# Rebalancing the opening row-normalisation phase and the last round's variance step across GpSimd, ScalarE, VectorE and the SP queue

A Trainium2 kernel in raw Bass, reviewed for correctness before it was run.

## The reference

~~~python
import numpy as np
import jax
import jax.numpy as jnp
def _softmax(x, axis=-1):
    return jax.nn.softmax(x, axis=axis)
def _gelu(x):
    return jax.nn.gelu(x, approximate=True)
def _silu(x):
    return jax.nn.silu(x)
def _sigmoid(x):
    return jax.nn.sigmoid(x)
def _layernorm(x, axis=-1, eps=1e-05):
    m = jnp.mean(x, axis=axis, keepdims=True)
    v = jnp.var(x, axis=axis, keepdims=True)
    return (x - m) / jnp.sqrt(v + eps)
def _scatter_add(tgt, idx, src, axis=0):
    return tgt.at[idx].add(src)
def _segment_sum(src, seg, n):
    return jax.ops.segment_sum(src, seg, n)
kernel_name = 'mk_gps_d1_gnn_r8_ff7e29'
def setup_inputs(seed: int=0):
    np.random.seed(seed)
    _w = jnp.asarray
    def _rec_inputs():
        import jax
        import jax.numpy as jnp
        _gk = jax.random.key(seed)
        x = -0.0002117 + 1 * jax.random.normal(jax.random.fold_in(_gk, 1), (12500, 256), jnp.float32)
        src = jax.random.randint(jax.random.fold_in(_gk, 2), (200000,), 0, 12500, jnp.int32)
        dst = jax.random.randint(jax.random.fold_in(_gk, 3), (200000,), 0, 12500, jnp.int32)
        _o = jnp.argsort(dst, stable=True)
        src = src[_o]
        dst = dst[_o]
        edge_weight = jax.random.uniform(jax.random.fold_in(_gk, 12), (200000,), jnp.float32, 0.0, 1)
        return (x, src, dst, edge_weight)
    x, src, dst, edge_weight = _rec_inputs()
    def _L0_gnn_setup():
        import jax, jax.numpy as jnp
        import numpy as np
        N_NODES = 12500
        key = jax.random.key(seed)
        k1, k2, k3, k4 = jax.random.split(key, 4)
        inp = jax.random.normal(k1, (12500, 256), dtype=jnp.float32)
        edge_index = jax.random.randint(k2, (2, 400000), 0, N_NODES, dtype=jnp.int64)
        edge_weight = jax.random.uniform(k3, (400000,), dtype=jnp.float32)
        fan_in, fan_out = (256, 256)
        limit = float(np.sqrt(6.0 / (fan_in + fan_out)))
        weight = jax.random.uniform(k4, (256, 256), dtype=jnp.float32, minval=-limit, maxval=limit)
        return {'input': inp, 'edge_index': edge_index, 'edge_weight': edge_weight, 'weight': weight}
    _L0_gnn_all = _L0_gnn_setup()
    _L0_gnn_in = {k: v for k, v in _L0_gnn_all.items() if k in ('weight',)}
    del _L0_gnn_all
    def _L0_mix_setup():
        import jax, jax.numpy as jnp
        import numpy as np
        import math
        EMBED = 256
        HEADS = 4
        HEAD_DIM = EMBED // HEADS
        OUT_DIM = 256
        LN_EPS = 1e-05
        def _qkv_init(key):
            spread = math.sqrt(3.0 / EMBED)
            gain, delta = (0.01, 0.01)
            w = jax.random.uniform(key, (EMBED, EMBED), minval=-spread, maxval=spread) * gain
            return w + delta * jnp.eye(EMBED, dtype=w.dtype)
        def _layer_norm(x, g, b):
            mu = jnp.mean(x, axis=-1, keepdims=True)
            var = jnp.mean(jnp.square(x - mu), axis=-1, keepdims=True)
            return (x - mu) * jax.lax.rsqrt(var + LN_EPS) * g + b
        def _split_heads(x, B, S):
            return x.reshape(B, S, HEADS, HEAD_DIM).transpose(0, 2, 1, 3)
        key = jax.random.key(seed)
        ks = jax.random.split(key, 6)
        seq = jax.random.normal(ks[0], (4, 1024, EMBED), dtype=jnp.float32)
        wq = _qkv_init(ks[1])
        wk = _qkv_init(ks[2])
        wv = _qkv_init(ks[3])
        bound = 1.0 / math.sqrt(EMBED)
        wo = jax.random.uniform(ks[4], (OUT_DIM, EMBED), minval=-bound, maxval=bound)
        bo = jax.random.uniform(ks[5], (OUT_DIM,), minval=-bound, maxval=bound)
        ln_k_g = jnp.ones((HEAD_DIM,), jnp.float32)
        ln_k_b = jnp.zeros((HEAD_DIM,), jnp.float32)
        ln_v_g = jnp.ones((HEAD_DIM,), jnp.float32)
        ln_v_b = jnp.zeros((HEAD_DIM,), jnp.float32)
        return {'seq': seq, 'wq': wq, 'wk': wk, 'wv': wv, 'wo': wo, 'bo': bo, 'ln_k_g': ln_k_g, 'ln_k_b': ln_k_b, 'ln_v_g': ln_v_g, 'ln_v_b': ln_v_b}
    _L0_mix_all = _L0_mix_setup()
    _L0_mix_in = {k: v for k, v in _L0_mix_all.items() if k in ('wq', 'wk', 'wv', 'wo', 'bo', 'ln_k_g', 'ln_k_b', 'ln_v_g', 'ln_v_b')}
    del _L0_mix_all
    def _L0_ffn_setup():
        import jax, jax.numpy as jnp
        import numpy as np
        C = 256
        EPS = 1e-05
        N_ITERS = 30
        def _layernorm(x, w, bias):
            mu = jnp.mean(x, axis=-1, keepdims=True)
            var = jnp.mean(jnp.square(x - mu), axis=-1, keepdims=True)
            return (x - mu) * jax.lax.rsqrt(var + EPS) * w + bias
        key = jax.random.key(seed)
        kx, kw, kb, klw, klb = jax.random.split(key, 5)
        x = jax.random.normal(kx, (8, 256, C), dtype=jnp.float32)
        bound = 1.0 / np.sqrt(C)
        W = jax.random.uniform(kw, (C, C), minval=-bound, maxval=bound, dtype=jnp.float32)
        b = jax.random.uniform(kb, (C,), minval=-bound, maxval=bound, dtype=jnp.float32)
        ln_w = jnp.ones((C,), dtype=jnp.float32)
        ln_b = jnp.zeros((C,), dtype=jnp.float32)
        return {'x': x, 'ln_w': ln_w, 'ln_b': ln_b, 'W': W, 'b': b}
    _L0_ffn_all = _L0_ffn_setup()
    _L0_ffn_in = {k: v for k, v in _L0_ffn_all.items() if k in ('ln_w', 'ln_b', 'W', 'b')}
    del _L0_ffn_all
    return {'x': x, 'src': src, 'dst': dst, 'edge_weight': edge_weight, 'L0_gnn_weight': _L0_gnn_in['weight'], 'L0_mix_wq': _L0_mix_in['wq'], 'L0_mix_wk': _L0_mix_in['wk'], 'L0_mix_wv': _L0_mix_in['wv'], 'L0_mix_wo': _L0_mix_in['wo'], 'L0_mix_bo': _L0_mix_in['bo'], 'L0_mix_ln_k_g': _L0_mix_in['ln_k_g'], 'L0_mix_ln_k_b': _L0_mix_in['ln_k_b'], 'L0_mix_ln_v_g': _L0_mix_in['ln_v_g'], 'L0_mix_ln_v_b': _L0_mix_in['ln_v_b'], 'L0_ffn_ln_w': _L0_ffn_in['ln_w'], 'L0_ffn_ln_b': _L0_ffn_in['ln_b'], 'L0_ffn_W': _L0_ffn_in['W'], 'L0_ffn_b': _L0_ffn_in['b']}
def reference(x, src, dst, edge_weight, L0_gnn_weight, L0_mix_wq, L0_mix_wk, L0_mix_wv, L0_mix_wo, L0_mix_bo, L0_mix_ln_k_g, L0_mix_ln_k_b, L0_mix_ln_v_g, L0_mix_ln_v_b, L0_ffn_ln_w, L0_ffn_ln_b, L0_ffn_W, L0_ffn_b):
    import jax
    import jax.numpy as jnp
    def _L0_gnn_ref(input, edge_index, edge_weight, weight):
        import jax, jax.numpy as jnp
        import numpy as np
        N_NODES = 12500
        support = input @ weight
        src, dst = (edge_index[0], edge_index[1])
        msgs = support[src] * edge_weight[:, None]
        agg = jax.ops.segment_sum(msgs, dst, num_segments=N_NODES)
        return jax.nn.relu(agg)
    def _L0_mix_ref(seq, wq, wk, wv, wo, bo, ln_k_g, ln_k_b, ln_v_g, ln_v_b):
        import jax, jax.numpy as jnp
        import numpy as np
        import math
        EMBED = 256
        HEADS = 4
        HEAD_DIM = EMBED // HEADS
        OUT_DIM = 256
        LN_EPS = 1e-05
        def _qkv_init(key):
            spread = math.sqrt(3.0 / EMBED)
            gain, delta = (0.01, 0.01)
            w = jax.random.uniform(key, (EMBED, EMBED), minval=-spread, maxval=spread) * gain
            return w + delta * jnp.eye(EMBED, dtype=w.dtype)
        def _layer_norm(x, g, b):
            mu = jnp.mean(x, axis=-1, keepdims=True)
            var = jnp.mean(jnp.square(x - mu), axis=-1, keepdims=True)
            return (x - mu) * jax.lax.rsqrt(var + LN_EPS) * g + b
        def _split_heads(x, B, S):
            return x.reshape(B, S, HEADS, HEAD_DIM).transpose(0, 2, 1, 3)
        B, S, _ = seq.shape
        q = _split_heads(seq @ wq.T, B, S)
        k = _split_heads(seq @ wk.T, B, S)
        v = _split_heads(seq @ wv.T, B, S)
        k = _layer_norm(k, ln_k_g, ln_k_b)
        v = _layer_norm(v, ln_v_g, ln_v_b)
        kv = jnp.einsum('bhsd,bhse->bhde', k, v) / S
        ga = jnp.einsum('bhsd,bhde->bhse', q, kv)
        ga = ga.transpose(0, 2, 1, 3).reshape(B, S, EMBED)
        return ga @ wo.T + bo
    def _L0_ffn_ref(x, ln_w, ln_b, W, b):
        import jax, jax.numpy as jnp
        import numpy as np
        C = 256
        EPS = 1e-05
        N_ITERS = 30
        def _layernorm(x, w, bias):
            mu = jnp.mean(x, axis=-1, keepdims=True)
            var = jnp.mean(jnp.square(x - mu), axis=-1, keepdims=True)
            return (x - mu) * jax.lax.rsqrt(var + EPS) * w + bias
        def step(h, _):
            h = h + 0.01 * jnp.tanh(h)
            h = h * jax.nn.sigmoid(h)
            h = _layernorm(h, ln_w, ln_b)
            h = jnp.einsum('bsc,dc->bsd', h, W) + b
            return (h, None)
        x, _ = jax.lax.scan(step, x, None, length=N_ITERS)
        return x
    edge_index = jnp.stack([src, dst])
    xn = _layernorm(x, axis=-1)
    x = x + _L0_gnn_ref(xn, edge_index, edge_weight, L0_gnn_weight) + _L0_mix_ref(xn[None], L0_mix_wq, L0_mix_wk, L0_mix_wv, L0_mix_wo, L0_mix_bo, L0_mix_ln_k_g, L0_mix_ln_k_b, L0_mix_ln_v_g, L0_mix_ln_v_b)[0]
    x = x + _L0_ffn_ref(_layernorm(x, axis=-1)[None], L0_ffn_ln_w, L0_ffn_ln_b, L0_ffn_W, L0_ffn_b)[0]
    return x
_drawn_inputs = setup_inputs
def setup_inputs(seed=0):
    import zlib
    import numpy as np
    out = dict(_drawn_inputs(seed))
    spreads = {'L0_mix_ln_k_g': (1.0, 0.6),
     'L0_mix_ln_k_b': (0.0, 0.8),
     'L0_mix_ln_v_g': (1.0, 0.6),
     'L0_mix_ln_v_b': (0.0, 0.8),
     'L0_ffn_ln_w': (1.0, 0.2),
     'L0_ffn_ln_b': (0.0, 0.1)}
    factors = {'L0_mix_wq': 8.0, 'L0_mix_wk': 8.0, 'L0_mix_wv': 8.0, 'L0_mix_wo': 8.0, 'L0_mix_bo': 4.023}
    for name, (base, spread) in spreads.items():
        noise = np.random.default_rng([zlib.crc32(name.encode()), seed]).standard_normal(out[name].shape)
        drawn = base * np.exp(spread * noise) if base else spread * noise
        out[name] = jnp.asarray(drawn.astype(out[name].dtype))
    for name, factor in factors.items():
        out[name] = (out[name] * factor).astype(out[name].dtype)
    return out
~~~

## The kernel before

This version passed the check below.

Parts that the change does not touch are left out, as marked.

~~~python
from contextlib import ExitStack
import concourse.bass as bass
from concourse import mybir
F32 = mybir.dt.float32
F32R = mybir.dt.float32r
I32 = mybir.dt.int32
ALU = mybir.AluOpType
ACT = mybir.ActivationFunctionType
AX_X = mybir.AxisListType.X
N, D, E = 12500, 256, 200000
HEADS, HD = 4, 64
STEPS = 30
EPS = 1e-5
R = 128
TILES = -(-N // R)
KC = 17
CAP = KC * 128
QUADS = 5
QT = 4
ROUND = QT * QUADS
ROUNDS = -(-TILES // ROUND)
SLOTS = 3 * QUADS
TRIPS = STEPS // 3
FIRST_ROUND = TILES - ROUND * (ROUNDS - 1)
EARLY_G = FIRST_ROUND + 2
EARLY_X = FIRST_ROUND
assert FIRST_ROUND % 2 == 0 and ROUND - QT < FIRST_ROUND <= ROUND
G_TRIPS = (TILES - EARLY_G) // 2
LAST_G = G_TRIPS // TRIPS
assert EARLY_G + 2 * G_TRIPS == TILES and LAST_G == ROUNDS - 2 and G_TRIPS == LAST_G * TRIPS + TRIPS - 1
A_ROWS = N // 128
A_DEEP = 4
A_GROUPS = A_ROWS // A_DEEP
A_RING = 8
A_KEPT = 4
A_REST = N - A_ROWS * 128
assert A_GROUPS * A_DEEP + 1 == A_ROWS and A_GROUPS % A_RING == 0 and 0 < A_REST <= 128
K_LOADS = A_GROUPS - A_KEPT
K_HELD = A_KEPT * A_DEEP
K_TILES = A_ROWS + 1
K_FIRST_LOADED = K_HELD + 2
assert K_FIRST_LOADED + K_LOADS * A_DEEP == K_TILES
UC = 125
BLOCKS, BLOCK = 125, 1600
def spread(n, steps):
# ... lines 46 to 49 left out
LEAD = 6
PER_STEP = 3
G_A = grouped((2, 3, 2, 2, 2, 2, 2, 2))
G_B = grouped((2, 3, 2, 3, 2, 3, 2))
A_FIRST, B_FIRST = 0, len(G_A)
HOT_LAG, MUL_LAG = 1, 2
A_TAIL, B_TAIL = 10, 2
assert B_FIRST + len(G_B) == SLOTS
MUL_EARLY = EARLY_G * KC - len(G_B[-1]) - len(G_B[-2])
HOT_EARLY = EARLY_G * KC - len(G_B[-1])
EARLY_STEPS = LEAD + -(-MUL_EARLY // PER_STEP) + 1
# ... lines 61 to 65 left out
def early_chunks(step, limit):
    return [divmod(i, KC) for i in range(max(0, (step - LEAD) * PER_STEP), min(limit, (step - LEAD + 1) * PER_STEP))]
def last_step(tile):
    return LEAD + (tile * KC + KC - 1) // PER_STEP
def tiles_at(step, lags):
    return [j for j in range(EARLY_G - 1) if last_step(j) + lags[last_step(j) >= K_TILES] == step]
COPY_LAG, TRANSPOSE_LAG, MULTIPLY_LAG, READ_LAG = (1, 0), (2, 1), (3, 1), (4, 2)
PAIRED = 16
UNCOVERED_GATHERS = 8
UNCOVERED_STEP = 1
SUMS_STEP = K_TILES
FOLD_STEP, MIX_STEP, MIX_SUM_STEP = SUMS_STEP + 2, SUMS_STEP + 3, SUMS_STEP + 4
assert last_step(PAIRED - 1) < MIX_STEP - 1
QUAD_STEP = (103, 104, 105, 106, 108)
QUAD_RSTD = (310, 313, 316, 319, 328)
NORM_LAG = (5, 5, 5, 5, 6)
START_STEP = 109
START_SHIFT, START_TRANSPOSE = 114, 116
START_RSTD = (330, 333, 336)
START_NORM = (337, 339)
FIND_AT, RANGES_AT = 5, 10
X_AT = (0, 6)
BY_ACT = {True: (0, 1, 2), False: (0, 1)}
BY_POOL = {True: (3,), False: (2, 3)}
BY_ACT_HALF, BY_POOL_HALF = (0,), (1,)
# ... lines 91 to 96 left out
def gathered(j, c):
# ... lines 98 to 100 left out
    return f"gathered_odd{k}", gathers_of(j) * 16 * len(range(k * PER_STEP, min(KC, (k + 1) * PER_STEP)))
def unit_tiles(n):
    return FIRST_ROUND % QT if n < TRIPS * SLOTS and n % QUADS == QUADS - 1 else QT
def quad_tiles(q):
# ... lines 105 to 107 left out
def build(nc, x, src, dst, ew, w_gnn, wq, wk_t, wv_t, wo_t, bo, gk, bk, gv, bv, ln_w, ln_b, wf_t, bf, out):
    xn_d = nc.dram_tensor("xn_d", [TILES * R, D], F32).ap()
    x1_d = nc.dram_tensor("x1_d", [TILES * R, D], F32).ap()
    gen_d = nc.dram_tensor("gen_d", [TILES * R + R, D], F32).ap()
# ... lines 112 to 116 left out
    with ctx:
        def sb(name, shape, dt=F32):
            return ctx.enter_context(nc.sbuf_tensor(name, shape, dt))
        made = {}
        def S(name):
            if name not in made:
                made[name] = ctx.enter_context(nc.semaphore(name))
# ... lines 124 to 210 left out
        def sb_first(name, shape, dt=F32):
            return first.enter_context(nc.sbuf_tensor(name, shape, dt))
# ... lines 213 to 218 left out
        T = sb("T", [128, ROUND, D])
# ... lines 220 to 235 left out
        a_x += [kept.enter_context(nc.sbuf_tensor(f"a_x{b}", [128, A_DEEP, D], F32)) for b in range(A_RING - A_KEPT, A_RING)]
        kept.close()
        plain = ExitStack()
        v_full = [plain.enter_context(nc.sbuf_tensor(f"v_full{b}", [128, 2, 4 * R], F32)) for b in range(2)]
# ... lines 240 to 243 left out
        TR = ctx.enter_context(nc.psum_tensor("TR", [128, 2, 512], F32))
        MM = [ctx.enter_context(nc.psum_tensor(f"MM{b}", [128, 2, 512], F32)) for b in range(2)]
        AGG = ctx.enter_context(nc.psum_tensor("AGG", [128, 512], F32))
        XB = ctx.enter_context(nc.psum_tensor("XB", [128, 512], F32))
        M_TR = [TR[:, 0, :], TR[:, 1, :]]
        K_TR = M_TR[0]
        K_MM = [MM[0][:, 0, :], MM[1][:, 0, :]]
        K_ACC = [MM[0][:, 1, :], MM[1][:, 1, :]]
# ... lines 252 to 259 left out
        def trips_of_f(eng, body):
            for r in range(ROUNDS):
                more = r < ROUNDS - 1
                for u in range(TRIPS):
                    end = u == TRIPS - 1
                    body(r * TRIPS + u, u % 2, r, u, end, more and not (end and r == LAST_G), more, not more and end)
        def k_rows(k):
            if k < K_HELD:
                return a_x[A_RING - A_KEPT + k // A_DEEP][:, k % A_DEEP, :]
            if k < K_FIRST_LOADED:
                return z_x[0:128 if k == K_HELD else A_REST, k - K_HELD, :]
            i = k - K_FIRST_LOADED
            return a_x[A_RING - A_KEPT + i // A_DEEP % A_KEPT][:, i % A_DEEP, :]
        def k_count(k):
            return A_REST if k == K_HELD + 1 else 128
        def inputs_loaded(j):
            return 16 * (QUADS + max(0, j - EARLY_X + 1))
        def messages(j):
            return TR[0:R, 1, 0:D] if j < PAIRED and j % 2 else AGG[0:R, 0:D]
        def xb_use(t, k):
            return t * 4 + (EARLY_G - 1 + k)
        @block.sync
        def _(sp):
            def a_load(g):
                b = g % A_RING
                sp.dma_start(a_x[b][:], deep(x, g * A_DEEP, A_DEEP)).then_inc(S(f"a_loaded{b}"), 16)
            for g in range(A_RING):
                a_load(g)
            sp.wait_ge(S("zeros_made"), 1)
            sp.dma_start(z_x[:, 0:1, :], deep(x, A_ROWS - 1, 1)).then_inc(S("z_loaded"), 16)
            sp.dma_start(z_x[0:A_REST, 1, :], x[A_ROWS * 128:N, :]).then_inc(S("z_loaded"), 16)
            for g in range(A_RING, A_GROUPS):
                sp.wait_ge(S(f"a_stored{g % A_RING}"), g // A_RING * 16)
                a_load(g)
            def g_load(j):
                e = j % 2
                if j >= 2:
                    for name, value in sorted({gathered(j - 2, c) for c in range(KC)}):
                        sp.wait_ge(S(name), value)
                    sp.wait_ge(S("edge_scalars_ready"), (j - 1) * 2)
                off = sp.value_load(off_row[0:1, j:j + 1], min_val=0, max_val=E - CAP)
                for t, a in ((src_cur, src), (dst_cur, dst), (w_cur, ew)):
                    sp.dma_start(t[e][:], a[bass.ds(off, CAP)].rearrange("(p k) -> p k", k=KC)).then_inc(S(f"edges_loaded{e}"), 16)
            def g_uncovered(j):
                sp.wait_ge(S("messages_copied"), j)
                row = sp.value_load(gen_row[0:1, j:j + 1], min_val=0, max_val=(TILES - 1) * R)
                sp.dma_start(g_u[0:R], gen_d[bass.ds(row, R), :]).then_inc(S("g_uncovered_loaded"), 16)
            def g_inputs(j, done):
                sp.wait_ge(S("g_done"), done)
                n = min(R, N - j * R)
                sp.dma_start(g_x[0:n], x[bass.ds(j * R, n), :]).then_inc(S("g_inputs_loaded"), 16)
            def x_load(i, use):
# ... lines 312 to 317 left out
            def out_store(r, q):
                sp.wait_ge(S("out_ready"), r * QUADS + (q + 1))
                first, tiles = first_tile(r) + QT * q, unit_tiles(r * TRIPS * SLOTS + q)
                whole = min(tiles, N // R - first)
                sp.dma_start(rows(out, first, whole), lane(x_cur, q, whole)).then_inc(S("out_stored"), 16)
                if whole < tiles:
# ... lines 324 to 332 left out
            with sp.Fori(0, n_u) as i:
                sp.wait_ge(S("u_added"), i * 16)
                sp.dma_start(u_src[0:UC], src[bass.ds(i * UC, UC)].unsqueeze(1)).then_inc(S("u_loaded"), 16)
                sp.dma_start(u_dst[0:UC], dst[bass.ds(i * UC, UC)].unsqueeze(1)).then_inc(S("u_loaded"), 16)
                sp.dma_start(u_w[0:UC], ew[bass.ds(i * UC, UC)].unsqueeze(1)).then_inc(S("u_loaded"), 16)
                sp.dma_start(u_row[0:UC, 0:UC], dst[bass.ds(i * UC, UC)].partition_broadcast(UC)).then_inc(S("u_loaded"), 16)
            sp.wait_ge(S("u_added"), n_u * 16)
            carry(sp)
            for b in range(A_RING):
                sp.wait_ge(S(f"a_stored{b}"), A_GROUPS // A_RING * 16)
            sp.wait_ge(S("z_stored"), 32)
            g_uncovered(0)
# ... lines 345 to 376 left out
            trips_of_f(sp, f_trip)
            sp.wait_ge(S("out_stored"), 16 * (QUADS * ROUNDS + 1))
        @block.gpsimd
        def _(pool):
            pool.memset(d_nxt[:], 1 << 20).then_inc(S("dst_next_filled"), 1)
            pool.memset(ident[:], 0.0).then_inc(S("pool_own"), 1)
            pool.memset(below[:], 0.0).then_inc(S("pool_own"), 1)
            pool.iota(iota_i[:], pattern=[[1, R]], base=0, channel_multiplier=0).then_inc(S("iotas_made"), 1)
            pool.iota(base_i[:], pattern=[[R, TILES]], base=0, channel_multiplier=0).then_inc(S("iotas_made"), 1)
            pool.iota(lane_i[:, 0:1], pattern=[[0, 1]], base=TILES * R, channel_multiplier=1).then_inc(S("iotas_made"), 1)
            pool.iota(lane_i[:, 1:3], pattern=[[R, 2]], base=0, channel_multiplier=R).then_inc(S("iotas_made"), 1)
            pool.wait_ge(S("pool_own"), 2)
            pool.affine_select(out=ident[:], in_=ident[:], compare_op=ALU.not_equal, fill=1.0, base=0,
                               pattern=[[-1, 128]], channel_multiplier=1).then_inc(S("masks_made"), 1)
            pool.affine_select(out=below[:], in_=below[:], compare_op=ALU.is_ge, fill=1.0, base=0,
                               pattern=[[1, R]], channel_multiplier=-1).then_inc(S("masks_made"), 1)
            def rstd(out_, var, n, after, value, done, p=R):
                pool.wait_ge(S(after), value)
                pool.tensor_tensor(out_, var, minus_half[0:p, 0:n], ALU.pow).then_inc(S(done), 1)
            for g in range(A_GROUPS):
                rstd(a_rs[g % A_RING][:], a_ve[g % A_RING][:], A_DEEP, "a_variance", g + 1, "a_rstd", 128)
                if g == FIND_AT:
                    pool.wait_ge(S("blocks_found"), 1)
                    for k in range(2):
                        pool.indirect_dma_start(d_row[k][0:TILES, :], None, dst_blocks,
                                                bass.IndirectOffsetOnAxis(ap=blk_i[0:TILES, k:k + 1], axis=0)).then_inc(S("blocks_gathered"), 16)
            rstd(z_rs[:], z_ve[:], 2, "a_variance", A_GROUPS + 1, "a_rstd", 128)
            def gather(j, c, freed):
                if c == 0:
                    pool.wait_ge(S(f"edges_loaded{j % 2}"), (j // 2 + 1) * 48)
                if freed is not None and gathered_earlier(j) >= 0:
                    pool.wait_ge(S("chunks_multiplied"), gathered_earlier(j) * KC + (freed + 1))
                pool.indirect_dma_start(gat[gathered_in(j)][c][:], None, xn_d,
                                        bass.IndirectOffsetOnAxis(ap=src_cur[j % 2][:, c:c + 1], axis=0)).then_inc(S(gathered(j, c)[0]), 16)
            def gather_uncovered():
                pool.wait_ge(S("offsets_ready"), 1)
                n_zero = pool.value_load(off_row[0:1, TILES + 1:TILES + 2], min_val=1, max_val=TILES // 2)
                n_u = pool.value_load(off_row[0:1, TILES:TILES + 1], min_val=1, max_val=E // UC)
                pool.wait_ge(S("zeroed"), n_zero * 16 + 16)
                carry(pool)
                with pool.Fori(0, n_u) as i:
                    pool.wait_ge(S("u_loaded"), i * 64 + 64)
# ... lines 419 to 429 left out
                pool.wait_ge(S("attention_copied"), i + 1)
                pool.tensor_tensor(x_1[0:R], x_r[0:R], g_out[e][0:R], ALU.add).then_inc(S("x_summed"), 1)
            def g_add_uncovered(j):
                pool.wait_ge(S("g_uncovered_loaded"), j * 16 + 16)
                pool.wait_ge(S("sums_copied"), j - (EARLY_G - 2))
                pool.tensor_tensor(g_agg[0:R], g_c[0:R], g_u[0:R], ALU.add).then_inc(S("messages_copied"), 1)
            def g_add_x(j, e):
                pool.wait_ge(S("g_inputs_loaded"), inputs_loaded(j))
                pool.wait_ge(S("relu_done"), j - (EARLY_G - 2))
                pool.wait_ge(S("x_summed"), j - EARLY_X - 1)
                pool.tensor_tensor(g_out[e][0:R], g_r[0:R], g_x[0:R], ALU.add).then_inc(S("g_done"), 1)
            def x_rstd(i):
                rstd(x_rs[0:R], x_ve[0:R], 1, "x_variance", i + 1, "x_rstd")
            def f_rstd(n, q):
                tiles = unit_tiles(n)
                rstd(rs[q][0:R, 0:tiles], ve[q][0:R, 0:tiles], tiles, "variance", n + 1, "rstd")
            def f_norm(n, q, tiles):
                pool.wait_ge(S("shifts"), n + 1)
                for t in tiles if unit_tiles(n) == QT else BY_POOL_HALF:
                    last = pool.tensor_scalar(T[0:R, q * QT + t, :], T[0:R, q * QT + t, :], rs[q][0:R, t:t + 1], sh[q][0:R, t:t + 1], ALU.mult, ALU.add)
                last.then_inc(S("normed_by_pool"), 1)
            for b in range(A_RING):
                pool.wait_ge(S(f"a_stored{b}"), A_GROUPS // A_RING * 16)
            pool.wait_ge(S("z_stored"), 32)
            for i in range(EARLY_G * KC):
                j, c = divmod(i, KC)
                if i == UNCOVERED_GATHERS:
                    gather_uncovered()
                gather(j, c, c)
                for q in range(QUADS):
                    if i == QUAD_RSTD[q]:
                        rstd(rs[q][0:R, 0:quad_tiles(q)], ve[q][0:R, 0:quad_tiles(q)], quad_tiles(q), "early_variance", q + 1, "early_rstd")
                for n in range(3):
                    if i == START_RSTD[n]:
# ... lines 464 to 467 left out
            def f_trip(t, h, r, u, end, g, xx, last):
                for s in range(SLOTS):
                    n = t * SLOTS + s
                    if g:
                        first_tile, second_tile = chunks_at(s, 0)
# ... lines 473 to 484 left out
                    for e in range(2):
                        if xx and s == X_AT[e] + 2:
                            x_sum(t * 2 + e, e)
                        if xx and s == X_AT[e] + 4:
                            x_rstd(t * 2 + e)
                    if not (last and s + 2 >= SLOTS):
                        f_norm(n + 2, (s + 2) % QUADS, BY_POOL[xx])
                    if not (last and s + 3 >= SLOTS):
                        f_rstd(n + 3, (s + 3) % QUADS)
            trips_of_f(pool, f_trip)
        @block.scalar
        def _(act):
            for p, e in ((0, 112), (112, BLOCKS)):
                act.dma_start(d_blk[p:e, :], dst_blocks[p:e]).then_inc(S("dst_loaded"), 16)
            act.wait_ge(S("dst_next_filled"), 1)
            dst_shifted = dst[1:1 + (BLOCKS - 1) * BLOCK].rearrange("(b k) -> b k", k=BLOCK)
            for p, e in ((0, 112), (112, BLOCKS - 1)):
                act.dma_start(d_nxt[p:e, :], dst_shifted[p:e]).then_inc(S("dst_loaded"), 16)
            act.dma_start(d_nxt[BLOCKS - 1:BLOCKS, 0:BLOCK - 1], dst[(BLOCKS - 1) * BLOCK + 1:E].unsqueeze(0)).then_inc(S("dst_loaded"), 16)
            def a_norm(g):
                b = g % A_RING
                act.wait_ge(S("a_shifts"), g + 1)
                for t in range(A_DEEP):
                    last = nc.scalar.activation(a_x[b][:, t, :], a_x[b][:, t, :], ACT.Identity, bias=a_sh[b][:, t:t + 1], scale=a_rs[b][:, t:t + 1])
                last.then_inc(S("a_normed"), 1)
            def a_store(g):
                b = g % A_RING
                act.wait_ge(S("a_normed"), g + 1)
                act.dma_start(deep(xn_d, g * A_DEEP, A_DEEP), a_x[b][:]).then_inc(S(f"a_stored{b}"), 16)
            for g in range(A_GROUPS):
                a_norm(g)
                a_store(g)
                if g == 0:
                    for t, a in ((w_kv[:, :, 0:D], wk_t), (w_kv[:, :, D:2 * D], wv_t), (w_raw[:], wf_t), (w_agg[:], w_gnn),
                                 (w_wq[:], wq), (w_wo[:], wo_t)):
                        act.dma_start(t, a.rearrange("(b p) n -> p b n", p=128)).then_inc(S("weights_loaded"), 16)
                if g == 1:
                    for b in range(2):
                        act.dma_start(lnw_c[:, b:b + 1], ln_w[b * 128:(b + 1) * 128].unsqueeze(1)).then_inc(S("weights_loaded"), 16)
                        act.dma_start(lnb_c[:, b:b + 1], ln_b[b * 128:(b + 1) * 128].unsqueeze(1)).then_inc(S("weights_loaded"), 16)
                    act.dma_start(c_row[:], bf.partition_broadcast(128)).then_inc(S("weights_loaded"), 16)
                    act.dma_start(bo_row[:], bo.partition_broadcast(128)).then_inc(S("weights_loaded"), 16)
                if g == 2:
                    for b in range(2):
                        act.dma_start(gk_row[:, b * HD:(b + 1) * HD], gk.partition_broadcast(128)).then_inc(S("weights_loaded"), 16)
                        act.dma_start(bk_row[:, b * HD:(b + 1) * HD], bk.partition_broadcast(128)).then_inc(S("weights_loaded"), 16)
                        act.dma_start(gv_col[b * HD:(b + 1) * HD, :], gv.unsqueeze(1)).then_inc(S("weights_loaded"), 16)
                        act.dma_start(bv_col[b * HD:(b + 1) * HD, :], bv.unsqueeze(1)).then_inc(S("weights_loaded"), 16)
                if g == 3:
                    act.wait_ge(S("zeros_made"), 2)
                    act.dma_start(gen_d[TILES * R:TILES * R + R, :], zeros[0:R, 0, :]).then_inc(S("zeroed"), 16)
            act.wait_ge(S("a_shifts"), A_GROUPS + 1)
            for t in range(2):
                last = nc.scalar.activation(z_x[:, t, :], z_x[:, t, :], ACT.Identity, bias=z_sh[:, t:t + 1], scale=z_rs[:, t:t + 1])
            last.then_inc(S("a_normed"), 1)
            act.wait_ge(S("a_normed"), A_GROUPS + 1)
            act.dma_start(deep(xn_d, A_ROWS - 1, 1), z_x[:, 0:1, :]).then_inc(S("z_stored"), 16)
            act.dma_start(xn_d[A_ROWS * 128:TILES * R, :], z_x[:, 1, :]).then_inc(S("z_stored"), 16)
            act.wait_ge(S("offsets_ready"), 1)
            n_zero = act.value_load(off_row[0:1, TILES + 1:TILES + 2], min_val=1, max_val=TILES // 2)
            with act.Fori(0, n_zero) as i:
                act.dma_start(rows(gen_d, i * 2, 2), zeros[0:R]).then_inc(S("zeroed"), 16)
            def xb_copy(v, raised):
# ... lines 548 to 572 left out
            def tanh(n, q, b):
                act.wait_ge(S("multiplied"), n + 1 - QUADS)
                nc.scalar.activation(lane(T, q, unit_tiles(n)), product(b, unit_tiles(n)), ACT.Tanh).then_inc(S("tanh_done"), 1)
            def tanh_first(q, ready, value, transposed, tiles):
                act.wait_ge(S(ready), value)
                act.wait_ge(S(*transposed[:1]), transposed[1])
                nc.scalar.activation(lane(T, q, tiles), lane(h_next, q, tiles), ACT.Tanh).then_inc(S("tanh_done"), 1)
            def silu(n, q):
                act.wait_ge(S("u_done"), n + 1)
                nc.scalar.activation(lane(T, q, unit_tiles(n)), lane(T, q, unit_tiles(n)), ACT.Silu).then_inc(S("silu_done"), 1)
            def norm(n, q, tiles):
                act.wait_ge(S("shifts"), n + 1)
                for t in tiles if unit_tiles(n) == QT else BY_ACT_HALF:
                    last = nc.scalar.activation(T[0:R, q * QT + t, :], T[0:R, q * QT + t, :], ACT.Identity, bias=sh[q][0:R, t:t + 1], scale=rs[q][0:R, t:t + 1])
                last.then_inc(S("normed"), 1)
# ... lines 588 to 595 left out
            def k_load(m):
                b = A_RING - A_KEPT + m % A_KEPT
                for slot in (range(A_RING) if m == 0 else ()):
                    act.wait_ge(S(f"a_stored{slot}"), A_GROUPS // A_RING * 16)
                act.dma_start(a_x[b][:], deep(xn_d, m * A_DEEP, A_DEEP)).then_inc(S(f"a_loaded{b}"), 16)
            def k_copy(k):
                b = k % 2
# ... lines 603 to 609 left out
            def k_square(k):
# ... lines 611 to 614 left out
                act.wait_ge(S("k_squares_summed"), k + 1)
                nc.scalar.activation(k_sd[b][0:n], k_ss[0:n], ACT.Sqrt, bias=eps_col[0:n, 0:1], scale=1.0 / HD).then_inc(S("k_deviation"), 1)
            def tanh_early(q):
                tanh_first(q, "early_normed", q + 1, ("early_transposed", q + 1), quad_tiles(q))
# ... lines 619 to 702 left out
        def _(dve):
# ... lines 704 to 712 left out
            v.memset(minus_half[:], -0.5).then_inc(S("vector_const"), 1)
            v.memset(eps_col[:], EPS).then_inc(S("vector_const"), 1)
            v.memset(k_sum[:], 0.0).then_inc(S("vector_const"), 1)
            for b in range(2):
# ... lines 717 to 758 left out
            def weights_kv():
                dve.wait_ge(S("weights_loaded"), 20 * 16)
                for b in range(2):
                    heads_of = w_kv[:, b, :].rearrange("p (h d) -> p h d", d=HD)
# ... lines 763 to 782 left out
            def a_bn(g):
                b = g % A_RING
                dve.wait_ge(S(f"a_loaded{b}"), g // A_RING * 16 + 16)
                for t in range(0, A_DEEP, 2):
                    last = v.bn_stats(a_st[b][:, t:t + 2].rearrange("p t k -> p (t k)"), a_x[b][:, t:t + 2].rearrange("p t f -> p f t"))
                last.then_inc(S("a_stats"), 1)
            def a_var(g):
                b = g % A_RING
                dve.wait_ge(S("a_stats"), g + 1)
                v.tensor_scalar(a_ve[b][:], a_st[b][:, :, 2], 1.0 / D, EPS, ALU.mult, ALU.add).then_inc(S("a_variance"), 1)
            def a_shift(g):
                b = g % A_RING
                dve.wait_ge(S("a_rstd"), g + 1)
                v.scalar_tensor_tensor(out=a_sh[b][:], in0=a_st[b][:, :, 1], scalar=-1.0, in1=a_rs[b][:], op0=ALU.mult, op1=ALU.mult).then_inc(S("a_shifts"), 1)
            for g in range(A_GROUPS):
                a_bn(g)
# ... lines 799 to 817 left out
            v.bn_stats(z_st[:].rearrange("p t k -> p (t k)"), z_x[:].rearrange("p t f -> p f t")).then_inc(S("a_stats"), 1)
            dve.wait_ge(S("a_stats"), A_GROUPS + 1)
            v.tensor_scalar(z_ve[:], z_st[:, :, 2], 1.0 / D, EPS, ALU.mult, ALU.add).then_inc(S("a_variance"), 1)
            dve.wait_ge(S("a_rstd"), A_GROUPS + 1)
            v.scalar_tensor_tensor(out=z_sh[:], in0=z_st[:, :, 1], scalar=-1.0, in1=z_rs[:], op0=ALU.mult, op1=ALU.mult).then_inc(S("a_shifts"), 1)
            def add_uncovered():
                dve.wait_ge(S("offsets_ready"), 1)
# ... lines 825 to 868 left out
            def k_stats(k):
                n = k_count(k)
                dve.wait_ge(S("k_squared"), k + 1)
                v.tensor_reduce(k_ss[0:n], k_sq[0:n].rearrange("p (h d) -> p h d", d=HD), AX_X, ALU.add).then_inc(S("k_squares_summed"), 1)
            def k_norm(k):
                b, n = k % 2, k_count(k)
# ... lines 875 to 879 left out
                v.tensor_tensor(k_n[b][0:n, :, 0:2 * HD].rearrange("p a (h d) -> p a h d", d=HD), K_MM[b][0:n].rearrange("p (a h d) -> p a h d", h=2, d=HD),
                                k_rs[b][0:n].rearrange("p (a h) -> p a h", h=2).unsqueeze(3).broadcast_to([n, 4, 2, HD]), ALU.mult).then_inc(S("k_normed"), 1)
                dve.wait_ge(S("k_normed"), k + 1)
                dve.wait_ge(S("k_added"), k)
                v.tensor_tensor(k_sum[0:n], k_sum[0:n], k_n[b][0:n, 0:2, 0:2 * HD], ALU.add).then_inc(S("k_added"), 1)
            def attention_sums():
                dve.wait_ge(S("k_outer_done"), K_TILES)
                dve.wait_ge(S("sums_spread"), 1)
                for hp in range(2):
# ... lines 889 to 894 left out
                    link(v.scalar_tensor_tensor(out=kv_b[:], in0=bk_row[:], scalar=float(N), in1=kv_b[:], op0=ALU.mult, op1=ALU.add))
                    link(v.tensor_scalar(kv_b[:], kv_b[:], bv_col[:, 0:1], None, ALU.mult))
                    link(v.tensor_tensor(kv_a[:], kv_a[:], kv_b[:], ALU.add))
                    for h in range(2):
                        part = slice(h * HD, (h + 1) * HD)
                        v.tensor_scalar(kv_t[part, hp, part], kv_a[part, part], 1.0 / N, None, ALU.mult).then_inc(S("kv_ready"), 1)
                    dve.wait_ge(S("kv_ready"), 2 * hp + 2)
# ... lines 902 to 910 left out
            def mix_fold():
                dve.wait_ge(S("mix_summed"), 1)
                link(v.tensor_tensor(bo_row[:], K_MM[0][:, 0:D], bo_row[:], ALU.subtract))
                for b in range(2):
                    v.scalar_tensor_tensor(out=w_mix[:, b, :], in0=bo_row[:], scalar=-1.0 / D, in1=w_mix[:, b, :], op0=ALU.mult, op1=ALU.add).then_inc(S("mix_ready"), 1)
            def x_stats(i):
                dve.wait_ge(S("x_summed"), i + 1)
# ... lines 918 to 921 left out
            def x_var(i):
                dve.wait_ge(S("x_mean"), i + 1)
                v.tensor_scalar(x_ve[0:R], x_mv[0:R, 1:2], EPS, None, ALU.add).then_inc(S("x_variance"), 1)
            def x_norm(i, at):
                dve.wait_ge(S("x_rstd"), i + 1)
                v.tensor_scalar(h_next[0:R, bass.ds(at, 1), :].rearrange("p t f -> p (t f)"), x_1[0:R], x_mv[0:R, 0:1], x_rs[0:R, 0:1],
                                ALU.subtract, ALU.mult).then_inc(S("x_normed"), 1)
            def quad_stats(q, rows_, tiles, done):
                for t in range(0, tiles, 2):
                    last = v.bn_stats(st[q][0:R, t:t + 2].rearrange("p t k -> p (t k)"), rows_[:, t:t + 2, :].rearrange("p t f -> p f t"))
                last.then_inc(S(done), 1)
            def quad_var(q, tiles, after, value, done):
                dve.wait_ge(S(after), value)
                v.tensor_scalar(ve[q][0:R, 0:tiles], st[q][0:R, 0:tiles, 2], 1.0 / D, EPS, ALU.mult, ALU.add).then_inc(S(done), 1)
            def quad_shift(q, tiles, after, value, done):
                dve.wait_ge(S(after), value)
                v.scalar_tensor_tensor(out=sh[q][0:R, 0:tiles], in0=st[q][0:R, 0:tiles, 1], scalar=-1.0, in1=rs[q][0:R, 0:tiles], op0=ALU.mult, op1=ALU.mult).then_inc(S(done), 1)
            def early_sum(q):
                tiles = quad_tiles(q)
                dve.wait_ge(S("g_done"), QT * q + tiles)
                dve.wait_ge(S("early_multiplied"), q + 1)
                v.tensor_tensor(lane(x_cur, q, tiles), product(q % 2, tiles), lane(x_cur, q, tiles), ALU.add).then_inc(S("early_summed"), 1)
                dve.wait_ge(S("early_summed"), q + 1)
                quad_stats(q, lane(x_cur, q, tiles), tiles, "early_stats")
                quad_var(q, tiles, "early_stats", q + 1, "early_variance")
            def f_sum(n, q, h):
                dve.wait_ge(S("tanh_done"), n + 1)
                out_ = lane(T, q, unit_tiles(n))
                v.scalar_tensor_tensor(out=out_, in0=out_, scalar=0.01, in1=h, op0=ALU.mult, op1=ALU.add).then_inc(S("u_done"), 1)
            def f_stats(n, q):
                dve.wait_ge(S("silu_done"), n + 1)
                quad_stats(q, lane(T, q, unit_tiles(n)), unit_tiles(n), "stats")
                quad_var(q, unit_tiles(n), "stats", n + 1, "variance")
            def f_shift(n, q):
                quad_shift(q, unit_tiles(n), "rstd", n + 1, "shifts")
            def f_low(n, b):
                dve.wait_ge(S("transposed_copied"), n + 1)
                banks = unit_tiles(n) // 2
                v.scalar_tensor_tensor(out=v_low[b][:, 0:banks], in0=TR[:, 0:banks, 0:4 * R], scalar=1.0, in1=v_high[b][:, 0:banks], op0=ALU.add, op1=ALU.subtract).then_inc(S("low_ready"), 1)
            def f_end(n, q, b, r):
                if r > 0:
                    dve.wait_ge(S("x_cur_loaded"), r * (16 * QUADS))
                dve.wait_ge(S("multiplied"), n + 1)
                tiles = unit_tiles(n)
                v.tensor_tensor(lane(x_cur, q, tiles), product(b, tiles), lane(x_cur, q, tiles), ALU.add).then_inc(S("out_ready"), 1)
            k_rest(0)
            k_rest(1)
            k_stats(0)
# ... lines 970 to 972 left out
            for s in range(EARLY_STEPS):
# ... lines 974 to 1009 left out
                for n in range(QUADS - 1):
                    if s == START_STEP + 1 + n:
                        f_sum(n, n, lane(h_next, n, unit_tiles(n)))
                for n in range(4):
                    if s == START_STEP + 3 + n:
# ... lines 1015 to 1022 left out
            def f_trip(t, h, r, u, end, g, xx, last):
                for s in range(SLOTS):
# ... lines 1025 to 1054 left out
                    if end and s + QUADS >= SLOTS:
                        f_end(n, q, b, r)
                        if not last:
                            dve.wait_ge(S("x_normed"), r * ROUND + QT * (q + 1))
                            f_sum(n + QUADS, q, lane(h_next, q, unit_tiles(n + QUADS)))
                    else:
                        f_sum(n + QUADS, q, product(b, unit_tiles(n)))
            trips_of_f(dve, f_trip)
        @block.tensor
        def _(pe):
# ... lines 1065 to 1099 left out
            def xb_multiply(w, use):
                pe.wait_ge(S("xb_copied"), use + 1)
                for b in range(2):
                    last = mm(XB[0:R, 0:D], xb_t[:, b, :], w[:, b, :], start=b == 0, stop=b == 1)
                last.then_inc(S("xb_multiplied"), 1)
            def g_transpose(j, read, value):
                pe.wait_ge(S("messages_copied"), j + 1)
                xb_transpose(g_agg, read, value)
            def x_transpose(i, read, value):
                pe.wait_ge(S("x_rows_loaded"), i * 16 + 16)
                xb_transpose(x_n, read, value)
            def k_transpose(k):
                n = k_count(k)
                if k < K_FIRST_LOADED:
                    pe.wait_ge(S("a_normed"), min(K_LOADS + k // A_DEEP, A_GROUPS) + 1)
                else:
                    m = (k - K_FIRST_LOADED) // A_DEEP
                    pe.wait_ge(S(f"a_loaded{A_RING - A_KEPT + m % A_KEPT}"), (A_GROUPS // A_RING + m // A_KEPT + 1) * 16)
                if k >= 1:
                    pe.wait_ge(S("k_split"), k)
                for h in range(2):
                    last = tp(K_TR[:, h * 128:h * 128 + n], k_rows(k)[0:n, h * 128:(h + 1) * 128], ident[0:n, 0:n])
                last.then_inc(S("k_transposed"), 1)
            def k_project(k):
                b, n = k % 2, k_count(k)
                pe.wait_ge(S("k_split"), k + 1)
                if k >= 2:
                    pe.wait_ge(S("k_normed"), k - 1)
                products = [(rows_[:, h, 0:n], w[:, h, :]) for h in range(2) for rows_, w in ((k_high[b], w_kv_high), (k_high[b], w_kv_low), (k_low[b], w_kv_high))]
                for i, (rows_, w) in enumerate(products):
                    last = mm(K_MM[b][0:n, :], rows_, w, start=i == 0, stop=i == len(products) - 1)
                last.then_inc(S("k_projected"), 1)
            def k_outer(k):
                b, n = k % 2, k_count(k)
                pe.wait_ge(S("k_normed"), k + 1)
                for hp in range(2):
                    last = mm(K_ACC[hp][:, 0:2 * HD + 1], k_n[b][0:n, 2 + hp, 0:2 * HD], k_n[b][0:n, hp, :],
                              start=k == 0, stop=k == K_TILES - 1)
                last.then_inc(S("k_outer_done"), 1)
# ... lines 1139 to 1267 left out
_INS = ["x", "src", "dst", "ew", "w_gnn", "wq", "wk_t", "wv_t", "wo_t", "bo", "gk", "bk", "gv", "bv", "ln_w", "ln_b", "wf_t", "bf"]
def kernel(**inputs):
# ... lines 1270 to 1282 left out
    for name in _INS:
        t = _np.ascontiguousarray(laid[name])
        arrays[f"in_{name}"] = t
        args.append(nc.dram_tensor(f"in_{name}", t.shape, _mybir.dt.from_np(t.dtype), kind="ExternalInput").ap())
    args.append(nc.dram_tensor("out_rows", (N, D), _mybir.dt.float32, kind="ExternalOutput").ap())
# ... lines 1288 to 1291 left out
~~~

## The change

The change evens out engine load at both ends of the kernel. In the opening phase GpSimd normalises the fourth tile of every group of `a_x` while ScalarE does the other three, and the small parameter loads leave the ScalarE queue for the SP queue. In the last round, where GpSimd has no gathers left, it also computes `ve` from the `bn_stats` output, so VectorE skips `quad_var` for units from `LAST_ROUND` on. A new semaphore, `a_normed_by_pool`, orders the stores and the early transposes after GpSimd's share.

~~~diff
--- before.py
+++ after.py
@@ -26,8 +26,9 @@
 EARLY_X = FIRST_ROUND
 assert FIRST_ROUND % 2 == 0 and ROUND - QT < FIRST_ROUND <= ROUND
 G_TRIPS = (TILES - EARLY_G) // 2
 LAST_G = G_TRIPS // TRIPS
+LAST_ROUND = (ROUNDS - 1) * TRIPS * SLOTS
 assert EARLY_G + 2 * G_TRIPS == TILES and LAST_G == ROUNDS - 2 and G_TRIPS == LAST_G * TRIPS + TRIPS - 1
 A_ROWS = N // 128
 A_DEEP = 4
 A_GROUPS = A_ROWS // A_DEEP
@@ -287,8 +288,18 @@
                 a_load(g)
             sp.wait_ge(S("zeros_made"), 1)
             sp.dma_start(z_x[:, 0:1, :], deep(x, A_ROWS - 1, 1)).then_inc(S("z_loaded"), 16)
             sp.dma_start(z_x[0:A_REST, 1, :], x[A_ROWS * 128:N, :]).then_inc(S("z_loaded"), 16)
+            for b in range(2):
+                sp.dma_start(lnw_c[:, b:b + 1], ln_w[b * 128:(b + 1) * 128].unsqueeze(1)).then_inc(S("weights_loaded"), 16)
+                sp.dma_start(lnb_c[:, b:b + 1], ln_b[b * 128:(b + 1) * 128].unsqueeze(1)).then_inc(S("weights_loaded"), 16)
+            sp.dma_start(c_row[:], bf.partition_broadcast(128)).then_inc(S("weights_loaded"), 16)
+            sp.dma_start(bo_row[:], bo.partition_broadcast(128)).then_inc(S("weights_loaded"), 16)
+            for b in range(2):
+                sp.dma_start(gk_row[:, b * HD:(b + 1) * HD], gk.partition_broadcast(128)).then_inc(S("weights_loaded"), 16)
+                sp.dma_start(bk_row[:, b * HD:(b + 1) * HD], bk.partition_broadcast(128)).then_inc(S("weights_loaded"), 16)
+                sp.dma_start(gv_col[b * HD:(b + 1) * HD, :], gv.unsqueeze(1)).then_inc(S("weights_loaded"), 16)
+                sp.dma_start(bv_col[b * HD:(b + 1) * HD, :], bv.unsqueeze(1)).then_inc(S("weights_loaded"), 16)
             for g in range(A_RING, A_GROUPS):
                 sp.wait_ge(S(f"a_stored{g % A_RING}"), g // A_RING * 16)
                 a_load(g)
             def g_load(j):
@@ -392,15 +403,23 @@
                                pattern=[[1, R]], channel_multiplier=-1).then_inc(S("masks_made"), 1)
             def rstd(out_, var, n, after, value, done, p=R):
                 pool.wait_ge(S(after), value)
                 pool.tensor_tensor(out_, var, minus_half[0:p, 0:n], ALU.pow).then_inc(S(done), 1)
+            def a_norm(g):
+                b = g % A_RING
+                pool.wait_ge(S("a_shifts"), g + 1)
+                t = A_DEEP - 1
+                pool.tensor_scalar(a_x[b][:, t, :], a_x[b][:, t, :], a_rs[b][:, t:t + 1], a_sh[b][:, t:t + 1], ALU.mult, ALU.add).then_inc(S("a_normed_by_pool"), 1)
             for g in range(A_GROUPS):
                 rstd(a_rs[g % A_RING][:], a_ve[g % A_RING][:], A_DEEP, "a_variance", g + 1, "a_rstd", 128)
+                if g >= 1:
+                    a_norm(g - 1)
                 if g == FIND_AT:
                     pool.wait_ge(S("blocks_found"), 1)
                     for k in range(2):
                         pool.indirect_dma_start(d_row[k][0:TILES, :], None, dst_blocks,
                                                 bass.IndirectOffsetOnAxis(ap=blk_i[0:TILES, k:k + 1], axis=0)).then_inc(S("blocks_gathered"), 16)
+            a_norm(A_GROUPS - 1)
             rstd(z_rs[:], z_ve[:], 2, "a_variance", A_GROUPS + 1, "a_rstd", 128)
             def gather(j, c, freed):
                 if c == 0:
                     pool.wait_ge(S(f"edges_loaded{j % 2}"), (j // 2 + 1) * 48)
@@ -441,8 +460,11 @@
             def x_rstd(i):
                 rstd(x_rs[0:R], x_ve[0:R], 1, "x_variance", i + 1, "x_rstd")
             def f_rstd(n, q):
                 tiles = unit_tiles(n)
+                if n >= LAST_ROUND:
+                    pool.wait_ge(S("stats"), n + 1)
+                    pool.tensor_scalar(ve[q][0:R], st[q][0:R, :, 2], 1.0 / D, EPS, ALU.mult, ALU.add).then_inc(S("variance"), 1)
                 rstd(rs[q][0:R, 0:tiles], ve[q][0:R, 0:tiles], tiles, "variance", n + 1, "rstd")
             def f_norm(n, q, tiles):
                 pool.wait_ge(S("shifts"), n + 1)
                 for t in tiles if unit_tiles(n) == QT else BY_POOL_HALF:
@@ -503,34 +525,23 @@
             act.dma_start(d_nxt[BLOCKS - 1:BLOCKS, 0:BLOCK - 1], dst[(BLOCKS - 1) * BLOCK + 1:E].unsqueeze(0)).then_inc(S("dst_loaded"), 16)
             def a_norm(g):
                 b = g % A_RING
                 act.wait_ge(S("a_shifts"), g + 1)
-                for t in range(A_DEEP):
+                for t in range(A_DEEP - 1):
                     last = nc.scalar.activation(a_x[b][:, t, :], a_x[b][:, t, :], ACT.Identity, bias=a_sh[b][:, t:t + 1], scale=a_rs[b][:, t:t + 1])
                 last.then_inc(S("a_normed"), 1)
             def a_store(g):
                 b = g % A_RING
                 act.wait_ge(S("a_normed"), g + 1)
+                act.wait_ge(S("a_normed_by_pool"), g + 1)
                 act.dma_start(deep(xn_d, g * A_DEEP, A_DEEP), a_x[b][:]).then_inc(S(f"a_stored{b}"), 16)
             for g in range(A_GROUPS):
                 a_norm(g)
                 a_store(g)
                 if g == 0:
                     for t, a in ((w_kv[:, :, 0:D], wk_t), (w_kv[:, :, D:2 * D], wv_t), (w_raw[:], wf_t), (w_agg[:], w_gnn),
                                  (w_wq[:], wq), (w_wo[:], wo_t)):
                         act.dma_start(t, a.rearrange("(b p) n -> p b n", p=128)).then_inc(S("weights_loaded"), 16)
-                if g == 1:
-                    for b in range(2):
-                        act.dma_start(lnw_c[:, b:b + 1], ln_w[b * 128:(b + 1) * 128].unsqueeze(1)).then_inc(S("weights_loaded"), 16)
-                        act.dma_start(lnb_c[:, b:b + 1], ln_b[b * 128:(b + 1) * 128].unsqueeze(1)).then_inc(S("weights_loaded"), 16)
-                    act.dma_start(c_row[:], bf.partition_broadcast(128)).then_inc(S("weights_loaded"), 16)
-                    act.dma_start(bo_row[:], bo.partition_broadcast(128)).then_inc(S("weights_loaded"), 16)
-                if g == 2:
-                    for b in range(2):
-                        act.dma_start(gk_row[:, b * HD:(b + 1) * HD], gk.partition_broadcast(128)).then_inc(S("weights_loaded"), 16)
-                        act.dma_start(bk_row[:, b * HD:(b + 1) * HD], bk.partition_broadcast(128)).then_inc(S("weights_loaded"), 16)
-                        act.dma_start(gv_col[b * HD:(b + 1) * HD, :], gv.unsqueeze(1)).then_inc(S("weights_loaded"), 16)
-                        act.dma_start(bv_col[b * HD:(b + 1) * HD, :], bv.unsqueeze(1)).then_inc(S("weights_loaded"), 16)
                 if g == 3:
                     act.wait_ge(S("zeros_made"), 2)
                     act.dma_start(gen_d[TILES * R:TILES * R + R, :], zeros[0:R, 0, :]).then_inc(S("zeroed"), 16)
             act.wait_ge(S("a_shifts"), A_GROUPS + 1)
@@ -950,9 +961,10 @@
                 v.scalar_tensor_tensor(out=out_, in0=out_, scalar=0.01, in1=h, op0=ALU.mult, op1=ALU.add).then_inc(S("u_done"), 1)
             def f_stats(n, q):
                 dve.wait_ge(S("silu_done"), n + 1)
                 quad_stats(q, lane(T, q, unit_tiles(n)), unit_tiles(n), "stats")
-                quad_var(q, unit_tiles(n), "stats", n + 1, "variance")
+                if n < LAST_ROUND:
+                    quad_var(q, unit_tiles(n), "stats", n + 1, "variance")
             def f_shift(n, q):
                 quad_shift(q, unit_tiles(n), "rstd", n + 1, "shifts")
             def f_low(n, b):
                 dve.wait_ge(S("transposed_copied"), n + 1)
@@ -1111,8 +1123,9 @@
             def k_transpose(k):
                 n = k_count(k)
                 if k < K_FIRST_LOADED:
                     pe.wait_ge(S("a_normed"), min(K_LOADS + k // A_DEEP, A_GROUPS) + 1)
+                    pe.wait_ge(S("a_normed_by_pool"), min(K_LOADS + k // A_DEEP + 1, A_GROUPS))
                 else:
                     m = (k - K_FIRST_LOADED) // A_DEEP
                     pe.wait_ge(S(f"a_loaded{A_RING - A_KEPT + m % A_KEPT}"), (A_GROUPS // A_RING + m // A_KEPT + 1) * 16)
                 if k >= 1:
~~~

## The check

The check is the build for the chip, then a run in the instruction-level simulator with its race detector on. The run must end, and the outputs must be finite and agree with the reference within bounds. The ways it can end:

A. it passes
B. a data race: two accesses to the same memory (SBUF, PSUM or DRAM) that nothing orders, a PSUM bank conflict among them
C. a semaphore race: a wait that different increments can meet, or an increment or clear that is not ordered with a wait and can change what the wait sees
D. deadlock or hang: instructions wait on each other for ever, whether the build finds the cycle, the simulator stops, or the run times out
E. NaN or inf turns up in an output or on the way
F. wrong values: finite, but they differ from the reference by more than the check allows
G. a read of memory that was never written or still holds another tile's data, or an access out of bounds
H. the build refuses the kernel: no space, an operand or instruction that the hardware rules do not allow, or a check of the builder such as low-precision accumulation
I. the chip stops the program with an error

## The review, before the run

**Constants.** TILES = 98, ROUNDS = 5, FIRST_ROUND = 18, A_GROUPS = 24, K_LOADS = 20, K_HELD = 16. LAST_ROUND = 4·10·15 = 600.

**`a_x` tile 3.**
- GpSimd writes it in place after `pool.wait_ge(S("a_shifts"), g + 1)`. That follows VectorE's `a_bn`, which waited for the load, so both the load and the statistics read are behind it.
- ScalarE now touches only tiles 0 to 2, so the two engines' writes are disjoint.
- The store waits on both `a_normed` and `a_normed_by_pool` at g + 1.
- The reload of a slot waits on `a_stored`, which follows both engines.
- `a_rs` and `a_sh` are rewritten at g + 8. That is behind `a_bn(g + 8)`, hence behind the reload and the store.

**Early transposes.**
- For k = 0 the waits are `a_normed` ≥ 21 and `a_normed_by_pool` ≥ 21, which is group 20.
- For k = 12..15 both are 24.
- For k = 16 and 17 they are 25 and min(25, 24) = 24. GpSimd raises exactly 24, so no wait is out of reach.
- Anything elsewhere that waits for `a_normed` ≥ 25 is also covered. ScalarE passes the wait for 24 in `a_store(23)` before it normalises `z_x`.

**Deadlock in the opening phase.**
- GpSimd now runs rstd(g), then a_norm(g − 1).
- a_norm(g − 1) needs a_shift(g − 1), which needs only rstd(g − 1), already issued.
- `a_store(g)` needs a_norm(g), hence rstd(g + 1) and a_var(g + 1). `a_bn(g + 1)` needs only the store of g − 7.
- A cycle would need VectorE's shift to lag its statistics by about seven groups.
- The last a_norm(23) precedes the `z_rs` rstd. `a_shifts` counts in order, so a_shift(23) precedes the `z_x` shift and does not need it.
- At g = 5, `blocks_found` comes from VectorE and adds no return path.

**Parameter loads.**
- ScalarE keeps 6 and SP issues 4 + 2 + 8 = 14, for a total of 20. `dve.wait_ge(S("weights_loaded"), 20 * 16)` therefore needs every one, and the order between queues does not matter.
- A hidden partial wait would become ambiguous. It would already have been unsafe, because DMAs on one queue do not complete in FIFO order (Trainium skill, "DMA: Bandwidth & Descriptors").
- The SP loads now sit behind `zeros_made` ≥ 1, and so does every later `a_load`. They no longer need ScalarE to reach g = 2.

**Last round, `st` and `ve`.**
- For n ≥ 600 `unit_tiles` is 4, so `ve[q][0:R]` and `st[q][0:R, :, 2]` match the former `0:tiles` slices, assuming those tensors are QT wide.
- GpSimd waits `stats` ≥ n + 1, raised on the last `bn_stats` of the unit.
- The next overwrite of `st[q]` is f_stats(n + 5). It follows f_shift(n), which waits `rstd` ≥ n + 1, raised after GpSimd's read.
- `ve[q]` was last written at n − 5, by VectorE for n = 600..604 and by GpSimd itself from 605 on. GpSimd has waited for that count, and its own earlier read is behind the `shifts` wait.
- GpSimd's read of its own `ve` is guarded by `variance` ≥ n + 1. The Trainium skill's "GPSIMD Engine Reference" asks for such a wait only when other cores' partitions are read, so this is stricter than that page asks.

**`variance` with two producers.**
- VectorE gives exactly 600 increments, for n = 0..599.
- GpSimd waits for 600 in f_rstd(599) before its first own increment, so 601 has one source. The `n` tests on both engines use the same unit number, so the trip that crosses from round 3 to 4 agrees.
- GpSimd waited on `variance` at the same program point before, and VectorE raised it right after `stats`, so no new cycle appears.

**Numerics and build.** Both normalisations compute x·rs + sh in fp32. `tensor_scalar` with pointer scalars already runs on GpSimd in `f_norm`. No new SBUF or PSUM is allocated, and only one semaphore is added.

**Least trusted place.** `weights_loaded`, now raised from two unordered queues, because not every wait on it is visible.

Chances: A 82, B 5, C 4, D 4, E 0.5, F 1.5, G 1, H 1.5, I 0.5.

Forecast: A.

## The result

The version passed the check. It also gave the right result on a Trainium2 chip.

## Which parts matter

Each of these was run through the same check:

- the change without its part at lines 403 to 445 (from `rstd(z_rs[:], z_ve[:], 2, "a_variance", A_GROUPS + 1, "a_rstd", 128)`) of the kernel before: deadlocked ("DeadlockException: Deadlock detected! / simulate(): machine quiescent with 26 timeline(s) still parked — deadlock: /   core 0 I-15543: parked on SemWait { wait: SyncWait { sync_type: semaphore, id: 170, ant_name: Some("a_normed_by_pool"), wait_mode: sem_ge_imm, wait_value: Some(24), wait_reg: None }, receive_overhead_ns: 4 }")
- the change without its part at lines 513 to 532 (from `act.dma_start(deep(xn_d, g * A_DEEP, A_DEEP), a_x[b][:]).then_inc(S(f"`) of the kernel before: failed with a data race ("RaceCondition: Single-core race (core 0) / READ(a_x0) without proper synchronization with prior op WRITE(a_x0) which is Pool instruction #17, but this READ is only synchronized with Pool instructions through #15. The current op is SDMA packets on HWDGE queue of Activation (qActDynamicHW) engines 0,1,2,3,4,5,6,7,8,9,10,11,12,13,14,15 (#5 on engine 0). / Prior Instruction I-4947 :  PL TensorScalarPtr wait:S[a_shifts]>=1 out=[dt.float32@a_x0_set+768:[[1024, 128], [1, 256]]] in=[dt.float32@a_x0_set+768:[[1024, 128], [1, 256]], dt.float32@a_rs0_set+3:[[4, 128")

## Why

The version passed the check. Two runs with a part left out bear on the sharing of `a_x` between ScalarE and GpSimd.

**The store of a group.** ScalarE now writes tiles 0 to 2 of `a_x[b]`, and GpSimd writes tile 3. The store reads all four, and `act.wait_ge(S("a_normed_by_pool"), g + 1)` is what orders it behind GpSimd.
- The run without the edits at lines 513 to 532, which also keeps the fourteen small loads on ScalarE's queue, lacks this wait, and the check reported a race on `a_x0`. The reader was SDMA on the Activation queue, and the writer was a GpSimd `TensorScalarPtr` waiting `a_shifts]>=1`.
- That wait is `g + 1` with g = 0. The offset +768 is 3·256, which is tile 3, so the writer is `a_norm(0)` on GpSimd.
- The report says the read was ordered only through Pool instruction #15, while the write is #17. This fits GpSimd's order of rstd(0), rstd(1), a_norm(0): ScalarE's wait on `a_shifts` reaches back only to the rstd.

**The last group.** Inside GpSimd's loop, `if g >= 1:` runs `a_norm(g - 1)`, so groups 0 to 22 raise `a_normed_by_pool` 23 times. The call `a_norm(A_GROUPS - 1)` after the loop gives the 24th.
- In code order, ScalarE's `a_store(23)` is the last call of its loop and needs 24. GpSimd's matching increment comes just after its own loop, before `rstd(z_rs[:], z_ve[:], 2, "a_variance", A_GROUPS + 1, "a_rstd", 128)`.
- The run named by that line left out the edits at lines 403 to 445, so GpSimd's `ve` step in `f_rstd` as well as this call. It ended in deadlock, and the wait reported is for 24 on this semaphore. This fits an increment that is never issued rather than a cycle.
- The excerpt does not name the waiting engine. `k_transpose` also waits for 24 for k = 12 to 17.

**Reuse of the slot.** The reload waits on `a_stored`, which lies behind both normalisations. This also protects `a_rs` and `a_sh`, whose next writes follow the reloaded group's statistics.

**The early transposes.** They read tile 3 as well, and wait `min(K_LOADS + k // A_DEEP + 1, A_GROUPS)`. The cap at 24 matters: without it, k = 16 and 17 would ask for 25, which GpSimd never raises (not run). Leaving this wait out is also not run, so its necessity is not shown.

**The last round.** LAST_ROUND is 4·10·15 = 600.
- VectorE raises `variance` only for n < 600, and GpSimd raises it for n ≥ 600 after `pool.wait_ge(S("stats"), n + 1)`. `f_rstd(599)` has already waited for 600, so the two sources do not overlap.
- `st[q]` is free for reuse because `f_shift(n)` waits on `rstd`, which follows GpSimd's read.
- Dropping only the VectorE test would give two writers of `ve`. Dropping only the GpSimd half would leave `f_rstd(600)` waiting for 601. Neither was run alone: the deadlocked run lacked the GpSimd half too, but its report names `a_normed_by_pool`, not `variance`.

**The parameter loads.** ScalarE's six and SP's fourteen make twenty, and the printed wait is `20 * 16`. The full count does not depend on which queue finishes first.

The evidence does not show whether any of this made the kernel faster. It tests none of the last-round or load-queue edits separately.

## On a chip

The version also gave the right result on a Trainium2 chip, which does not show that every timing there is safe. The simulator's order of events is one possible timing; the Trainium skill's "DMA: Bandwidth & Descriptors" says DMA completion is not FIFO per issuing engine, and the printed `weights_loaded` wait respects that by asking for the full count of twenty loads. Speed on the chip is not shown.

## The review in hindsight

The forecast was right. The deciding steps were the two that the left-out runs later confirmed: "The store waits on both `a_normed` and `a_normed_by_pool` at g + 1", and "GpSimd raises exactly 24, so no wait is out of reach". The first names the wait whose absence gave the race. The second counts the increments, the last of which comes from the call after the loop.

The no-cycle argument for the opening phase was thinner. "A cycle would need VectorE's shift to lag its statistics by about seven groups" bounds the danger without fixing the actual lag; the lines that set it are left out above, and the pass closes the point.

The place given least trust, `weights_loaded`, did no harm. The places shown to be sensitive were the store's second wait and the call after GpSimd's loop, which the review had cleared with numbers.

## What to carry to other kernels

When one engine's share of a buffer moves to another engine, every reader of the whole buffer must be ordered after each producer. Here one missing wait before a DMA store was a data race, although the store still waited on the other engine.
When the moved work runs one iteration behind inside a loop, count the increments to the end: the lag leaves one call to make after the loop, and without it the last waiter is parked for ever.
